# Continuous-filter graph convolution with bucketed edge messages and node update

A Trainium2 kernel in raw Bass, and a series of changes to it. Each change is traced through the code, then its result is given.

The kernel goes through the edges in units of 512, one unit a beat, with four tiles of 128 lanes to a unit. TensorE computes the filter network and the target features, VectorE marks each edge's bucket in `onehot`, and `rank` accumulates in `p_pos` how many earlier edges fell into each bucket, from which `places` and `row_numbers` derive a row for every message. GpSimd scatters the messages to `sorted_rows` in DRAM, and the bucket rows are loaded again and summed by matmuls into node aggregates, which feed the output layers. The engines run the same beats with different lags, and counting semaphores such as `s_hot`, `s_rank`, `s_place` and `s_idx`, raised once per unit, order the ring slots and PSUM buffers.

## The inputs

The reference program's inputs, by name, type and shape:

~~~text
x: float32 [12500, 128]
src: int32 [400000]
dst: int32 [400000]
edge_attr_20: float32 [400000, 20]
edge_weight: float32 [400000]
L0_gnn_W_in2f: float32 [128, 128]
L0_gnn_W_f1: float32 [128, 20]
L0_gnn_b_f1: float32 [128]
L0_gnn_W_f2: float32 [128, 128]
L0_gnn_b_f2: float32 [128]
L0_gnn_W_o1: float32 [128, 128]
L0_gnn_b_o1: float32 [128]
L0_gnn_W_o2: float32 [128, 128]
L0_gnn_b_o2: float32 [128]
~~~

## The kernel

This version passes the check below. Parts that the changes do not touch are left out, as marked.

~~~python
import numpy as np
import concourse.bass as bass
from concourse import mybir
from contextlib import ExitStack
F32, BF16, I32, U16 = mybir.dt.float32, mybir.dt.bfloat16, mybir.dt.int32, mybir.dt.uint16
ALU = mybir.AluOpType
ACT = mybir.ActivationFunctionType
AX = mybir.AxisListType
LANES = 128
TILES_U = 4
UNIT = LANES * TILES_U
UNITS_P = 2
PAIR = UNIT * UNITS_P
TILES_P = TILES_U * UNITS_P
BODY = 4
DEEP = 7
PARTS = 3
WINDOW = LANES
BANK = 512
NODE_P = 112
NODE_G = 4
GROUP = NODE_G * NODE_P
H_TILES = 4
H_GROUP = H_TILES * LANES
H_AHEAD = 2
H_DEEP = 3
H_SQRT = 26
H_FROM = 30
H_STORE = 8
H_LAND = 21
H_ONE = 2
H_STATS = 2
CHUNK = 112
BUCKETS = 112
SIZES = [112, 112, 112, 112, 80, 80, 56, 40, 40, 40]
TILES_R = [5, 5, 5, 5, 4, 4, 3, 2, 2, 2]
LOOPED = 4
TOGETHER = {5: 1, 4: 2, 3: 2, 2: 4, 1: 4}
CAP_T = 5
CAP = CAP_T * LANES
SPACE = CAP + LANES
FILLED = 384
BUFS = 3
SEG_LAG = 8
PEEL = 3
PEEL_FIRST = 21
PREP_FIRST = 60
RING = 4
SEGS = 4
SLOT_T = 8
TAIL_MORE = 7
LOADS_AT = 1
LOADS_EVERY = 4
SMU_S = 2.5 * 0.99 * 2 ** 0.5
SMU_W = 0.99 / SMU_S
SMU_L = 0.01 / SMU_W
EPS = 1e-5
class Count:
    def __init__(self, base, per_iter=0, i=None):
        self.base, self.per_iter, self.i = base, per_iter, i
    def value(self, times=1, plus=0):
        fixed = self.base * times + plus
        return fixed if self.i is None else self.i * (self.per_iter * times) + fixed
    def over(self, ways):
        return Count(self.base // ways, self.per_iter // ways, self.i)
def wait_for(eng, sem, at, times=1, plus=0):
    v = at.value(times, plus)
    if at.i is None and v <= 0:
        return
    eng.wait_ge(sem, v)
def build(nc, n_nodes, n_edges, n_real, F, R, t):
# ... lines 72 to 83 left out
    spray = full_lanes // 16 * 16
    n_h = -(-n_nodes // H_GROUP)
    h_rows = n_h * H_GROUP
    h_full = n_nodes // LANES
    h_rest_rows = n_nodes - h_full * LANES
    assert h_rows >= n_nodes + WINDOW - 1
    x_chunks = [(0, 1), (1, H_AHEAD)] + [(g, min(g + 4, n_h)) for g in range(H_AHEAD, n_h, 4)]
    chunk_of = [next(k for k, (lo, hi) in enumerate(x_chunks) if lo <= g < hi) for g in range(n_h)]
    r_tiles = CHUNK * TILES_U
    real_tiles = -(-n_real // LANES)
    PREPS = 12
    ROW = F + 1
    buf_rows = BUCKETS * SPACE
# ... lines 97 to 101 left out
    for r in range(rounds):
        some = TOGETHER[TILES_R[r]]
        per = BUCKETS // some
        span = SIZES[r + 1] - (SEG_LAG if r + 2 == rounds else 0) if r + 1 < rounds else per
        for j in range(per):
            at = starts[r + 1] + SEG_LAG + j * span // per
            items_of.setdefault(at, []).append((r, j))
        first_item.append(first_item[r] + per)
        first_sum.append(first_sum[r] + (per // 2 if some == 1 else per))
    h3 = nc.dram_tensor("h3", [h_rows, PARTS * F], BF16, kind="Internal")
    ends16 = nc.dram_tensor("ends16", [1, n_edges], U16, kind="Internal")
    reach_dram = nc.dram_tensor("reach_dram", [chunks, CHUNK], F32, kind="Internal")
    sorted_rows = nc.dram_tensor("sorted_rows", [BUFS * buf_rows, ROW], F32, kind="Internal")
    ctx = ExitStack()
    with ctx:
        def sb(name, shape, dt=F32, stack=ctx):
            return stack.enter_context(nc.sbuf_tensor(name, shape, dt))
        def ps(name, shape, dt=F32):
            return ctx.enter_context(nc.psum_tensor(name, shape, dt))
        def sem(name):
            return ctx.enter_context(nc.semaphore(name))
# ... lines 123 to 173 left out
        hg = sb("hg", [LANES, 2, TILES_U, F])
        msg = sb("msg", [LANES, RING, TILES_U, ROW])
        row_idx = sb("row_idx", [LANES, RING, TILES_U], I32)
        place = sb("place", [LANES, 2, TILES_U])
        place_max = sb("place_max", [LANES, RING, TILES_U])
        start_at = sb("start_at", [LANES, RING, TILES_U])
        onehot = sb("onehot", [LANES, RING, TILES_U, BUCKETS], BF16)
        product = sb("product", [LANES, TILES_U, BUCKETS], BF16)
        stats = sb("stats", [LANES, 2, H_TILES, 6])
        mean_var = sb("mean_var", [LANES, n_h * H_TILES, 2])
        rstd = sb("rstd", [LANES, n_h * H_TILES])
        shift = sb("shift", [LANES, n_h * H_TILES])
        with ExitStack() as ahead_only:
            x_all = sb("x_all", [LANES, n_h * H_TILES, F], F32, ahead_only)
            hn = sb("hn", [LANES, 2, H_TILES, F], F32, ahead_only)
            hT = sb("hT", [F, 2, H_TILES, LANES], F32, ahead_only)
# ... lines 190 to 244 left out
        s_ends = [sem(f"s_ends{q}") for q in range(2)]
        s_win = [sem(f"s_win{q}") for q in range(2)]
        s_scat = [sem(f"s_scat{k}") for k in range(RING)]
        s_segld = [sem(f"s_segld{k}") for k in range(SEGS)]
        s_z, s_gelu, s_smu, s_w, s_pick, s_ph, s_hg, s_prod, s_turn, s_msg, s_key = (
            sem(n) for n in ("s_z", "s_gelu", "s_smu", "s_w", "s_pick", "s_ph", "s_hg", "s_prod", "s_turn", "s_msg", "s_key"))
        s_hot, s_rank, s_place, s_idx, s_total, s_count = (
            sem(n) for n in ("s_hot", "s_rank", "s_place", "s_idx", "s_total", "s_count"))
        s_seghot, s_seg, s_agg = sem("s_seghot"), sem("s_seg"), sem("s_agg")
        g_ld, g_win, g_z, g_gelu, g_smu, g_w, g_ph, g_hg, g_msg, g_keyed, g_hot, g_seg, g_agg, g_clear = (
            sem(n) for n in ("g_ld", "g_win", "g_z", "g_gelu", "g_smu", "g_w", "g_ph", "g_hg", "g_msg", "g_keyed", "g_hot",
                             "g_seg", "g_agg", "g_clear"))
        s_xb = sem("s_xb")
        s_xl = [sem(f"s_xl{b}") for b in range(DEEP)]
        s_u, s_oe, s_os, s_om, s_of = (sem(n) for n in ("s_u", "s_oe", "s_os", "s_om", "s_of"))
        s_out = [sem(f"s_out{b}") for b in range(DEEP)]
        N_LD = 5
# ... lines 262 to 271 left out
        def h_bank(g):
            return p_seg[1][:, :].rearrange("p (k n) -> p k n", k=H_TILES)
        def peel(rnd):
            return PEEL_FIRST if rnd == 0 else PEEL if rnd < LOOPED else SIZES[rnd] // BODY
        def h_ready(p):
            return 1 if p < H_ONE else min(n_h, H_AHEAD + max(0, p - H_LAND))
        def h_at(st, lag):
            at = st.c - H_FROM - lag
            if st.i is not None or st.rnd > 0 or at < 0 or at % 2:
                return None
            g = H_AHEAD + at // 2
            return g if g < n_h else None
# ... lines 284 to 301 left out
        class Beat:
            def __init__(self, rnd, i, c):
                self.rnd, self.i, self.c = rnd, i, c
            def first(self, back):
                return starts[self.rnd] + self.c - back
            def has(self, back=0):
                return self.i is not None or 0 <= self.first(back) < n_units
            def at(self, back=0):
                return Count(self.first(back), BODY if self.i is not None else 0, self.i)
            def pair(self, back=0):
                return Count(self.first(back) // 2, BODY // 2 if self.i is not None else 0, self.i)
            def rnd_of(self, back=0):
                return self.rnd if self.first(back) >= starts[self.rnd] or self.i is not None else self.rnd - 1
            def opens(self, back=0):
                return self.i is None and self.has(back) and self.first(back) in starts
            def chunk(self, back=0):
                return self.first(back) // CHUNK if self.i is None and self.has(back) and self.first(back) % CHUNK == 0 else None
            def q(self, back=0):
                return (self.c - back) // 2 % 2
            def v(self, back=0):
                return (self.c - back) % 2
            def ring(self, back=0):
                return (self.c - back) % RING
            def items(self, back=0):
                if self.i is None:
                    return [Item(r, j) for r, j in items_of.get(self.first(back), ())]
                return [Item(self.rnd - 1, self.c - SEG_LAG - back, self.i, BODY)] if self.rnd > 0 else []
            def group(self, back=0):
                g = self.first(back) - n_units - SEG_LAG
                return g if self.i is None and 0 <= g < n_groups else None
        def beats(eng, step, tail=True):
            for rnd in range(rounds):
                for c in range(BODY * peel(rnd)):
# ... lines 335 to 341 left out
        def stored(slot, units):
            return sum(min(TILES_U, max(0, real_tiles - n * TILES_U)) for n in range(slot, units, RING))
# ... lines 344 to 350 left out
        def _(sp):
            def load_x(k):
                lo, hi = (g * H_TILES for g in x_chunks[k])
                if hi <= h_full:
                    sp.dma_start(x_all[:, lo:hi, :], x_view[:, lo:hi, :]).then_inc(s_x[k], 16)
                else:
                    sp.wait_ge(s_xpad, 1)
                    sp.dma_start(x_all[:, lo:h_full, :], x_view[:, lo:h_full, :]).then_inc(s_x[k], 16)
                    sp.dma_start(x_all[0:h_rest_rows, h_full, :], t["x"][h_full * LANES:n_nodes, :]).then_inc(s_x[k], 16)
            def load_attr(p, q):
                wait_for(sp, s_z, p, 2, -2)
                sp.sem_inc(s_carry, 1)
                sp.dma_start(attr[0:R, q, :], t["attrT"][:, bass.ds(p.value() * PAIR, PAIR)]).then_inc(s_attr[q], 16)
            def load_ends(p, q):
                if p.i is None and 2 * p.base % CHUNK == 0:
                    sp.wait_ge(s_e16[2 * p.base // CHUNK], 16)
                wait_for(sp, s_pick, p, 2, -2)
                sp.sem_inc(s_carry, 1)
                sp.dma_start(ends[:, q, :], ends16[:, bass.ds(p.value() * PAIR, PAIR)].to_broadcast([LANES, PAIR])
                             ).then_inc(s_ends[q], 16)
            def store_first(g):
                sp.wait_ge(s_h2, g + 1)
                sp.dma_start(h3_view[:, g * H_TILES:(g + 1) * H_TILES, :],
                             h_parts[:, g % H_DEEP, :, :, :].rearrange("p n s f -> p n (s f)")).then_inc(s_hst[g % H_DEEP], 16)
# ... lines 375 to 384 left out
            sp.dma_start(w_f2[:, :], t["w_f2T"]).then_inc(s_w_f2, 16)
            sp.dma_start(bias_w[:, :], t["biases"][0, 0, :].unsqueeze(1)).then_inc(s_w_f2, 16)
            load_ends(Count(0), 0)
            sp.dma_start(unit_first[:, :], t["unit_first"]).then_inc(s_firsts, 16)
            load_attr(Count(1), 1)
            load_ends(Count(1), 1)
            load_x(2)
            for dst, src in ((w_o1[:, :], t["w_o1T"]), (w_o2[:, :], t["w_o2T"]),
                             (bias_o1[:, :], t["biases"][0, 1, :].unsqueeze(1)),
                             (bias_o2[:, :], t["biases"][0, 2, :].partition_broadcast(NODE_P)),
                             (bias_f2[:, :], t["biases"][0, 0, :].partition_broadcast(LANES))):
                sp.dma_start(dst, src).then_inc(s_ld, 16)
            sp.wait_ge(s_first, 16)
            store_first(0)
            def load_pair(p, q):
                if p.i is not None or p.base >= 2:
                    load_attr(p, q)
                    load_ends(p, q)
                if p.i is None and p.base == H_ONE:
                    store_first(1)
                first = sp.value_load(win_first[0:1, bass.ds(p.value(), 1)], min_val=0, max_val=n_nodes - 1)
                if p.i is None:
                    ready = h_ready(p.base)
                    for b in range(H_DEEP):
                        sp.wait_ge(s_hst[b], 16 * ((ready + H_DEEP - 1 - b) // H_DEEP))
                wait_for(sp, s_ph, p, 2, -2)
                sp.sem_inc(s_carry, 1)
                sp.dma_start(win[:, q, :], h3[bass.ds(first, WINDOW), :]).then_inc(s_win[q], 16)
            def load_buckets(it):
                if it.x.i is None and it.x.base == first_item[it.rnd]:
                    for k in range(RING):
                        sp.wait_ge(s_scat[k], 16 * stored(k, starts[it.rnd + 1]))
                    for b in range(H_DEEP):
                        sp.wait_ge(s_hst[b], 16 * ((n_h + H_DEEP - 1 - b) // H_DEEP))
                wait_for(sp, s_seg, it.x, 1, 1 - SEGS)
                sp.sem_inc(s_carry, 1)
                rows = bucket_rows[it.rnd % BUFS][bass.ds(it.bucket, it.some), 0:it.tiles * LANES, :]
                sp.dma_start(seg[:, it.slot, 0:it.some * it.tiles, :].rearrange("p (l n) f -> p l (n f)", l=it.some),
                             rows.rearrange("l (p n) f -> p l (n f)", n=it.tiles)).then_inc(s_segld[it.slot], 16)
            def step(st):
                if st.has() and st.v() == 0:
                    load_pair(st.pair(), st.q())
                if st.rnd == 0 and st.i is None and st.c % 2 and st.c // 2 + 3 < len(x_chunks):
                    load_x(st.c // 2 + 3)
                for it in st.items(-1):
                    load_buckets(it)
                if st.i is None and st.rnd == chunks and st.c == 0:
                    sp.wait_ge(s_prep, PREPS * chunks)
                    for q in range(chunks):
                        sp.dma_start(reach_dram[q, :].unsqueeze(1), unit_reach[:, q:q + 1]).then_inc(s_reach, 16)
                    sp.wait_ge(s_reach, 16 * chunks)
                    sp.dma_start(all_reach[:, :, :], reach_dram[:, :].unsqueeze(0)).then_inc(s_reach_ld, 16)
                if st.i is None and st.rnd == rounds - 2 and st.c % LOADS_EVERY == 0 and st.c // LOADS_EVERY < DEEP:
                    node_loads(st.c // LOADS_EVERY, 0)
                if st.group(LOADS_AT) is not None and st.group(LOADS_AT) >= DEEP:
                    node_loads(st.group(LOADS_AT), 0)
            def node_loads(g, turn):
                deep, before = g % DEEP, turn * (n_groups // DEEP) + g // DEEP
                sp.wait_ge(s_out[deep], 48 * before)
                rows = slice(g * NODE_G, (g + 1) * NODE_G)
                for lo, hi in lots:
# ... lines 446 to 454 left out
            def everywhere():
                sp.wait_ge(s_z, n_units)
                sp.wait_ge(s_ph, n_units)
                with sp.Fori(0, n_units) as u:
                    sp.wait_ge(g_msg, u)
# ... lines 460 to 467 left out
        def _(pool):
# ... lines 469 to 486 left out
            for m in (ident, ident_bf):
                pool.affine_select(out=m[:, :], in_=m[:, :], compare_op=ALU.not_equal, fill=1.0, base=0,
                                   pattern=[[-1, LANES]], channel_multiplier=1).then_inc(s_pool, 1)
            pool.affine_select(out=before[:, :], in_=before[:, :], compare_op=ALU.is_gt, fill=0.0, base=0,
                               pattern=[[1, LANES]], channel_multiplier=-1).then_inc(s_pool2, 1)
            pool.affine_select(out=not_before[:, :], in_=not_before[:, :], compare_op=ALU.is_ge, fill=0.0, base=0,
                               pattern=[[-1, LANES]], channel_multiplier=1).then_inc(s_pool2, 1)
            def scatter(n, slot, tiles=TILES_U):
                wait_for(pool, s_idx, n, 1, 1)
                wait_for(pool, s_key, n, 1, 1)
                wait_for(pool, s_msg, n, 1, 1)
                if n.i is not None or n.base + 3 <= n_units:
                    wait_for(pool, s_w, n, 1, 3)
                else:
                    pool.wait_ge(s_w, n_units)
                pool.sem_inc(s_go, 1)
                for k in range(tiles):
                    pool.indirect_dma_start(out=sorted_rows[:, :],
                                            out_offset=bass.IndirectOffsetOnAxis(ap=row_idx[:, slot, k:k + 1], axis=0),
                                            in_=msg[:, slot, k, :], in_offset=None).then_inc(s_scat[slot], 16)
            def step(st):
                if st.opens(2) and st.has(2):
                    if 0 < st.rnd_of(2) < BUFS:
                        pool.wait_ge(s_zero[st.rnd_of(2)], 16 * BUCKETS)
                    if st.rnd_of(2) >= BUFS:
                        pool.wait_ge(s_seg, first_item[st.rnd_of(2) - BUFS + 1])
                if st.i is None and st.rnd == 0 and st.c == mid_step:
                    pool.wait_ge(s_zero[0], 16 * BUCKETS)
                if st.has(2):
                    n = st.at(2)
                    scatter(n, st.ring(2), TILES_U if n.i is not None else max(0, min(TILES_U, real_tiles - n.base * TILES_U)))
            def add_bias(g, turn):
                deep, times = g % DEEP, turn * (n_groups // DEEP) + g // DEEP + 1
                pool.wait_ge(s_xl[deep], 48 * times)
                pool.tensor_tensor(x_out[:, deep, :, :], x_out[:, deep, :, :], bias_o2[:, :].unsqueeze(1).to_broadcast([NODE_P, NODE_G, F]),
                                   ALU.add).then_inc(s_xb, 1)
            beats(pool, step, tail=False)
            for g in range(n_groups):
                add_bias(g, 0)
            def everywhere():
                rows = seg[:, :, :, :].rearrange("p a b c -> p (a b c)").bitcast(BF16)[:, 0:TILES_U * PARTS * F].rearrange(
                    "p (k f) -> p k f", k=TILES_U)
                pool.wait_ge(s_seg, first_item[rounds])
                with pool.Fori(0, n_units) as u:
                    pool.wait_ge(g_ld, u * 32 + 32)
# ... lines 532 to 540 left out
        def _(act):
            def load_round(r):
                act.dma_start(dst_i[:, :], t["dst_unit"][r * CHUNK:(r + 1) * CHUNK, :]).then_inc(s_dst, 16)
                act.dma_start(src_i[:, :], t["src_col"][:, r * r_tiles:(r + 1) * r_tiles]).then_inc(s_src, 16)
# ... lines 545 to 557 left out
            def normalize(g):
                act.wait_ge(s_shift, min(g, H_AHEAD) + 1)
                if g >= 2:
                    act.wait_ge(s_hT, g - 1)
# ... lines 562 to 571 left out
            def first_part(g):
                act.wait_ge(s_hm, g + 1)
                if g >= H_DEEP:
                    act.wait_ge(s_hst[g % H_DEEP], 16 * (g // H_DEEP))
                act.copy(h_parts[:, g % H_DEEP, :, 0, :], h_bank(g)[:, :, :]).then_inc(s_h0, 1)
            def second_part(g):
                act.wait_ge(s_hr, g + 1)
                act.copy(h_parts[:, g % H_DEEP, :, 1, :], h_rest[:, :, :]).then_inc(s_h1, 1)
# ... lines 580 to 583 left out
            def fill(b, bucket):
                rows = sorted_rows[bass.ds(b * buf_rows + bucket * SPACE + FILLED, fill_rows), :]
                act.dma_start(rows.rearrange("(p n) f -> p (n f)", p=LANES), zero_rows[:, :]).then_inc(s_zero[b], 16)
# ... lines 587 to 605 left out
            def keys(n, slot, rnd):
                wait_for(act, s_scat[slot], n.over(RING), 16 * TILES_U)
                act.activation(msg[:, slot, :, F], node_p[:, bass.ds(n.value(TILES_U), TILES_U)], ACT.Copy,
                               bias=float(LANES * (rnd + 1))).then_inc(s_key, 1)
# ... lines 610 to 613 left out
            def weigh(n, slot):
                wait_for(act, s_turn, n, 1, 1)
                wait_for(act, s_scat[slot], n.over(RING), 16 * TILES_U)
                for k in range(TILES_U):
                    last = act.activation(msg[:, slot, k, 0:F], p_m[:, k, :], ACT.Copy, scale=weight[:, bass.ds(n.value(TILES_U, k), 1)])
                last.then_inc(s_msg, 1)
            def limits(n, slot, rnd):
                wait_for(act, s_idx, n, 1, 1 - RING)
                tiles = bass.ds(n.value(TILES_U), TILES_U)
                act.activation(place_max[:, slot, :], node_l[:, tiles], ACT.Identity, scale=float(SPACE), bias=last_row[:, rnd:rnd + 1])
                act.activation(start_at[:, slot, :], earlier[:, tiles], ACT.Copy).then_inc(s_limit, 1)
            def step(st):
                if st.rnd == 0 and st.i is None and st.c == 0:
                    gelu_of(st.at(), st.v())
                    act.wait_ge(s_last, 1)
                    act.wait_ge(s_prep, PREPS - 1)
                    limits(st.at(), st.ring(), st.rnd)
                    return
                if st.rnd == 0 and st.i is None and st.c == 1:
                    take_targets(st.at(1), st.v(1))
                    gelu_of(st.at(), st.v())
                    limits(st.at(), st.ring(), st.rnd)
                    transposed(1)
                    for k in range(4):
                        fill(0, k)
                    return
                if st.rnd == 0 and st.i is None and st.c == 4:
                    act.wait_ge(s_prep, PREPS)
                    load_round(1)
                if st.has(0):
                    gelu_of(st.at(), st.v())
                if st.i is None and st.rnd == 0 and st.c == H_SQRT:
                    deviations(H_AHEAD, n_h)
                if h_at(st, 0) is not None:
                    normalize(h_at(st, 0))
# ... lines 649 to 673 left out
                if st.has(2):
                    keys(st.at(2), st.ring(2), st.rnd_of(2))
                    weigh(st.at(2), st.ring(2))
                if st.has(1):
                    take_targets(st.at(1), st.v(1))
                if st.has(0):
                    if st.chunk() is not None:
                        act.wait_ge(s_prep, PREPS * (st.chunk() + 1))
                    limits(st.at(), st.ring(), st.rnd)
                if st.rnd == 0 and st.i is None and st.c == 2:
                    first_part(1)
                if st.rnd == 0 and st.i is None and st.c == 3:
                    second_part(1)
                if st.group(2) is not None:
                    hidden_out(st.group(2), 0)
                if st.group(6) is not None:
                    node_stores(st.group(6), 0)
            def hidden_out(g, turn):
                b, n = g % 2, turn * n_groups + g
                act.wait_ge(s_u, n + 1)
                if n > 1:
                    act.wait_ge(s_os, n - 1)
                inner = p_u[b][:, :, :].rearrange("p a n -> p (a n)")[:, 0:GROUP]
                act.activation(hid_gelu[:, b, :], inner, ACT.Gelu, scale=SMU_S, bias=bias_gelu[:, :])
                act.activation(hid_lin[:, b, :], inner, ACT.Identity, scale=SMU_L, bias=bias_lin[:, :]).then_inc(s_oe, 1)
# ... lines 699 to 724 left out
        def _(dve):
# ... lines 726 to 730 left out
            def node_stats(g):
                dve.wait_ge(s_x[chunk_of[g]], 32 if x_chunks[chunk_of[g]][1] * H_TILES > h_full else 16)
                if g >= 2:
                    dve.wait_ge(s_ag, g - 1)
# ... lines 735 to 751 left out
            def rest_of_h(g):
                dve.wait_ge(s_h0, g + 1)
                if g >= 1:
                    dve.wait_ge(s_h2, g)
                dve.tensor_tensor(h_rest[:, :, :], h_bank(g)[:, :, :],
                                  h_parts[:, g % H_DEEP, :, 0, :], ALU.subtract).then_inc(s_hr, 1)
            def third_part(g):
                dve.wait_ge(s_h1, g + 1)
                dve.tensor_tensor(h_parts[:, g % H_DEEP, :, 2, :], h_rest[:, :, :], h_parts[:, g % H_DEEP, :, 1, :], ALU.subtract).then_inc(s_h2, 1)
# ... lines 761 to 821 left out
            dve.wait_ge(s_firsts, 32)
            dve.tensor_scalar(win_row[:, :], win_i[:, :], lane[:, :], None, ALU.add).then_inc(s_win_row, 1)
            dve.tensor_copy(unit_low[:, :], unit_first[:, :]).then_inc(s_low, 1)
            prepare(0, 7)
            dve.wait_ge(s_win_row, 1)
            dve.wait_ge(s_iota, 1)
            def rest_of_first():
                for r in range(rounds):
                    last = dve.tensor_scalar(last_row[:, r:r + 1], lane[:, :], float(LANES * TILES_R[r] + r % BUFS * buf_rows), None, ALU.add)
                last.then_inc(s_last, 1)
                for k in range(8, PREPS - 1):
                    prepare(0, k)
# ... lines 834 to 845 left out
            def smu(n, v):
                wait_for(dve, s_gelu, n, 1, 1)
                wait_for(dve, s_w, n, 1, -1)
                dve.scalar_tensor_tensor(act1[:, v, :], p_z[:, :], SMU_L, gelu[:, v, :], ALU.mult, ALU.add).then_inc(s_smu, 1)
            def pick_target(n, p, q, v):
                wait_for(dve, s_ph, n, 1, -1)
                dve.tensor_scalar(pick[:, v, :], ends[:, q, v * UNIT:(v + 1) * UNIT], win_row[:, bass.ds(p.value(), 1)], None,
                                  ALU.is_equal).then_inc(s_pick, 1)
            def bucket_of(n, slot):
                wait_for(dve, s_rank, n, 1, 2 - RING)
                dve.tensor_tensor(onehot[:, slot, :, :], p_iota[:, 0:BUCKETS].unsqueeze(1).to_broadcast([LANES, TILES_U, BUCKETS]),
                                  node_l[:, bass.ds(n.value(TILES_U), TILES_U)].unsqueeze(2).to_broadcast([LANES, TILES_U, BUCKETS]),
                                  ALU.is_equal).then_inc(s_hot, 1)
            def product_of(n, v):
                wait_for(dve, s_hg, n, 1, 1)
                wait_for(dve, s_w, n, 1, 1)
                dve.scalar_tensor_tensor(hg[:, v, :, :], p_w[:, :, :], bias_w[:, :], hg[:, v, :, :], ALU.add, ALU.mult
                                         ).then_inc(s_prod, 1)
            def places(n, v, slot, half):
                wait_for(dve, s_rank, n, 1, 1)
                wait_for(dve, s_idx, n, 1, -1)
                wait_for(dve, s_limit, n, 1, 1)
                for k in range(TILES_U):
                    last = dve.tensor_tensor_reduce(out=product[:, k, :], in0=onehot[:, slot, k, :], in1=p_pos[:, 0:BUCKETS],
                                                    scale=1.0, scalar=start_at[:, slot, k:k + 1], op0=ALU.mult, op1=ALU.add,
                                                    accum_out=place[:, v, k:k + 1])
                if half:
                    last = dve.scalar_tensor_tensor(counts[:, rounds, :], p_pos[0:1, 0:BUCKETS], float(CAP - FILLED), seed_row[:, 0, :],
                                                    ALU.add, ALU.subtract)
                last.then_inc(s_place, 1)
            def row_numbers(n, v, slot):
                wait_for(dve, s_place, n, 1, 1)
                wait_for(dve, s_scat[slot], n.over(RING), 16 * TILES_U)
                dve.tensor_tensor(row_idx[:, slot, :], place[:, v, :], place_max[:, slot, :], ALU.min).then_inc(s_idx, 1)
            def totals(rnd):
                dve.wait_ge(s_total, rnd + 1)
                if rnd < BUFS:
                    dve.tensor_tensor(counts[:, rnd, :], p_pos[0:1, 0:BUCKETS], seed_row[:, rnd % BUFS, :], ALU.subtract).then_inc(s_count, 1)
                else:
                    dve.scalar_tensor_tensor(counts[:, rnd, :], p_pos[0:1, 0:BUCKETS],
                                             float((CAP + FILLED) // 2 + (CAP - FILLED) // 2 - LANES * TILES_R[rnd]),
                                             seed_row[:, rnd % BUFS, :], ALU.add, ALU.subtract).then_inc(s_count, 1)
            def bucket_hot(it):
                wait_for(dve, s_segld[it.slot], it.x.over(SEGS), 16, 16)
# ... lines 890 to 895 left out
            def gather_sum(it):
# ... lines 897 to 902 left out
                else:
                    dve.tensor_tensor(rows, rows, new, ALU.add).then_inc(s_agg, 1)
            def step(st):
                if st.has() and st.v() == 0:
                    wait_for(dve, s_ends[st.q()], st.pair().over(2), 16, 16)
                for it in st.items():
                    bucket_hot(it)
                if st.rnd == 0 and st.i is None and st.c == 0:
                    dve.wait_ge(s_prep, 4)
                    smu(st.at(), st.v())
                    bucket_of(st.at(), st.ring())
                    pick_target(st.at(), st.pair(), st.q(), st.v())
                    rest_of_first()
                    return
                if st.rnd == 0 and st.i is None and st.c == 1:
                    places(st.at(1), st.v(1), st.ring(1), False)
                    row_numbers(st.at(1), st.v(1), st.ring(1))
                    product_of(st.at(1), st.v(1))
                    smu(st.at(), st.v())
                    pick_target(st.at(), st.pair(), st.q(), st.v())
                    bucket_of(st.at(), st.ring())
                    return
                if st.chunk() is not None:
                    dve.wait_ge(s_prep, PREPS * (st.chunk() + 1))
                if st.has():
                    smu(st.at(), st.v())
                    pick_target(st.at(), st.pair(), st.q(), st.v())
                    bucket_of(st.at(), st.ring())
                if st.i is None and st.c == 1 and st.rnd >= 1:
                    totals(st.rnd - 1)
                if st.has(1):
                    places(st.at(1), st.v(1), st.ring(1), st.i is None and st.rnd == 0 and st.c == mid_step + 1)
                for it in st.items(1):
                    if it.closes:
                        gather_sum(it)
                if st.has(1):
                    row_numbers(st.at(1), st.v(1), st.ring(1))
                    product_of(st.at(1), st.v(1))
                if st.rnd == 0 and st.i is None and st.c == 2:
                    rest_of_h(1)
                if st.rnd == 0 and st.i is None and st.c == 3:
                    third_part(1)
                    dve.wait_ge(s_low, 1)
                    prepare(0, PREPS - 1)
                if st.rnd == 0 and st.i is None and st.c == H_STATS + 3:
                    set_limits()
                if st.rnd == 0 and st.i is None and st.c == H_STATS + 4:
                    set_seeds()
                if stats_at(st, 0) is not None:
                    node_stats(stats_at(st, 0))
                if stats_at(st, 1) is not None:
                    node_moments(stats_at(st, 1))
                if st.i is None and st.rnd == 0 and st.c == H_SQRT + 1:
                    node_scale(H_AHEAD, n_h, H_AHEAD + 1)
                if st.i is None and st.rnd == 0 and st.c == H_SQRT + 2:
# ... lines 958 to 970 left out
            def check():
                most = (CAP - FILLED) / 2
                dve.wait_ge(s_count, rounds)
                dve.wait_ge(s_reach_ld, 16)
                dve.tensor_reduce(reach[:, 1:2], all_reach[:, :, :].rearrange("p r l -> p (r l)"), axis=AX.X, op=ALU.max)
# ... lines 976 to 983 left out
            def smu_out(g, turn):
                b, n = g % 2, turn * n_groups + g
                dve.wait_ge(s_oe, n + 1)
                if n > 1:
                    dve.wait_ge(s_om, n - 1)
                dve.tensor_tensor(hid[:, b, :], hid_gelu[:, b, :], hid_lin[:, b, :], ALU.add).then_inc(s_os, 1)
            def output(g, turn):
                b, deep, n = g % 2, g % DEEP, turn * n_groups + g
                dve.wait_ge(s_om, n + 1)
                dve.wait_ge(s_xb, n + 1)
                dve.tensor_tensor(x_out[:, deep, :, :], p_out[b][0:NODE_P, :].rearrange("p (k n) -> p k n", k=NODE_G),
                                  x_out[:, deep, :, :], ALU.add).then_inc(s_of, 1)
            beats(dve, step)
            def everywhere():
                dve.memset(agg[:, :, :], 0.0).then_inc(g_clear, 1)
                dve.wait_ge(g_clear, 1)
                with dve.Fori(0, n_units) as u:
                    dve.wait_ge(g_gelu, u + 1)
                    dve.scalar_tensor_tensor(act1[:, 0, :], p_z[:, :], SMU_L, gelu[:, 0, :], ALU.mult, ALU.add).then_inc(g_smu, 1)
                    dve.tensor_scalar(g_p1[:, :], node_p[:, bass.ds(u * TILES_U, TILES_U)], 1.0, None, ALU.add)
                    dve.wait_ge(g_w, u + 1)
# ... lines 1005 to 1007 left out
                    for l in range(BUCKETS):
# ... lines 1009 to 1015 left out
                        dve.wait_ge(g_seg, u * BUCKETS + (l + 1))
                        dve.tensor_tensor(agg[:, l, :], agg[:, l, :], p_seg[0][:, 0:NODE_P], ALU.add).then_inc(g_agg, 1)
                for g in range(n_groups + 1):
                    if g < n_groups:
# ... lines 1020 to 1024 left out
        def _(pe):
            pe.wait_ge(s_pool, 4)
            def transpose_nodes(g):
                pe.wait_ge(s_hn, g + 1)
                if g >= 1:
                    pe.wait_ge(s_hTs, g)
                for k in range(H_TILES):
                    last = pe.transpose(p_seg[0][:, k * LANES:(k + 1) * LANES], hn[:, g % 2, k, :], ident[:, :])
                last.then_inc(s_hT, 1)
            def first_layer(g):
                pe.wait_ge(s_hTs, g + 1)
                if g >= 1:
                    pe.wait_ge(s_hr, g)
                for k in range(H_TILES):
                    last = pe.matmul(h_bank(g)[:, k, :], hT[:, g % 2, k, :], w_in[:, :], start=True, stop=True)
                last.then_inc(s_hm, 1)
# ... lines 1041 to 1045 left out
            def filter1(n, p, q, v):
                if v == 0:
                    wait_for(pe, s_attr[q], p.over(2), 16, 16)
                wait_for(pe, s_smu, n)
                pe.matmul(p_z[:, :], w_f1[:, :], attr[:, q, v * UNIT:(v + 1) * UNIT], start=True, stop=True).then_inc(s_z, 1)
            def filter2(n, v):
                wait_for(pe, s_smu, n, 1, 1)
                wait_for(pe, s_prod, n)
                pe.matmul(p_w[:, :, :].rearrange("f k e -> f (k e)"), w_f2[:, :], act1[:, v, :], start=True, stop=True).then_inc(s_w, 1)
            def turn(n, v):
                wait_for(pe, s_prod, n, 1, 1)
# ... lines 1057 to 1060 left out
            def targets(n, p, q, v):
                if v == 0:
                    wait_for(pe, s_win[q], p.over(2), 16, 16)
                wait_for(pe, s_pick, n, 1, 1)
                wait_for(pe, s_hg, n)
                for part in range(PARTS):
                    last = pe.matmul(p_h[:, :, :].rearrange("f k e -> f (k e)"), win[:, q, part * F:(part + 1) * F], pick[:, v, :],
                                     start=(part == 0), stop=(part == PARTS - 1))
                last.then_inc(s_ph, 1)
            def counted(slot, rnd):
                for k in range(TILES_U):
                    last = pe.matmul(p_pos[:, 0:BUCKETS], not_before[:, :], onehot[:, slot, k, :], start=False, stop=False,
                                     skip_group_check=True)
                return last
            def rank(n, slot, rnd, opens):
                wait_for(pe, s_hot, n, 1, 1)
                wait_for(pe, s_place, n)
                if opens:
                    if rnd > 0:
                        counted((slot - 1) % RING, rnd - 1).then_inc(s_total, 1)
                        pe.wait_ge(s_count, rnd)
                    pe.matmul(p_pos[:, 0:BUCKETS], step_rows[:, :], seeds[:, rnd % BUFS, :], start=True, stop=False,
                              skip_group_check=True)
                else:
                    counted((slot - 1) % RING, rnd)
                for k in range(TILES_U):
                    last = pe.matmul(p_pos[:, 0:BUCKETS], before[:, :], onehot[:, slot, k, :], start=False, stop=False,
                                     skip_group_check=True)
                last.then_inc(s_rank, 1)
            def bucket_sum(it):
                wait_for(pe, s_segld[it.slot], it.x.over(SEGS), 16, 16)
                wait_for(pe, s_seghot, it.x, 1, 1)
                if it.opens:
                    wait_for(pe, s_agg, it.n, 1, -1)
                for l in range(it.some):
                    out = p_seg[it.bank][:, it.col + l * NODE_P:it.col + (l + 1) * NODE_P]
                    for k in range(it.tiles):
                        last = pe.matmul(out, seg[:, it.slot, l * it.tiles + k, 0:F], seg_hot[:, it.slot, l * it.tiles + k, :],
                                         start=(k == 0), stop=(k == it.tiles - 1))
                last.then_inc(s_seg, 1)
            def hidden(g, turn):
                b, n = g % 2, turn * n_groups + g
                if turn == 0:
                    pe.wait_ge(s_agg, first_sum[rounds - 1] + g + 1)
                if n > 1:
                    pe.wait_ge(s_oe, n - 1)
                pe.matmul(p_u[b][:, :, :].rearrange("p a n -> p (a n)")[:, 0:GROUP], w_o1[:, :],
                          agg[:, g * NODE_G:(g + 1) * NODE_G, :], start=True, stop=True).then_inc(s_u, 1)
            def last_layer(g, turn):
                b, n = g % 2, turn * n_groups + g
# ... lines 1111 to 1117 left out
            def step(st):
                if st.rnd == 0 and st.i is None and st.c == 1:
                    pe.wait_ge(s_scaled, 1)
                    filter2(st.at(1), st.v(1))
                    pe.wait_ge(s_pool2, 2)
                    pe.wait_ge(s_seeds, 1)
                    rank(st.at(1), st.ring(1), st.rnd_of(1), st.opens(1))
                    targets(st.at(1), st.pair(1), st.q(1), st.v(1))
                    filter1(st.at(), st.pair(), st.q(), st.v())
                    transpose_nodes(1)
                    return
                if st.rnd == rounds - 1 and st.c == 0:
                    pe.wait_ge(s_ld, 16 * N_LD)
                    pe.wait_ge(s_scaled_out, 1)
                if st.has():
                    filter1(st.at(), st.pair(), st.q(), st.v())
                for it in st.items(1):
                    bucket_sum(it)
                if st.has(2):
                    turn(st.at(2), st.v(2))
                if st.has(1):
                    rank(st.at(1), st.ring(1), st.rnd_of(1), st.opens(1))
                    targets(st.at(1), st.pair(1), st.q(1), st.v(1))
                    filter2(st.at(1), st.v(1))
                if st.rnd == 0 and st.i is None and st.c == 2:
                    first_layer(1)
                if h_at(st, 1) is not None:
                    transpose_nodes(h_at(st, 1))
                if h_at(st, 3) is not None:
                    first_layer(h_at(st, 3))
                if st.i is None and st.rnd == rounds and st.c == 1:
                    pe.wait_ge(s_place, n_units)
                    counted((n_units - 1) % RING, rounds - 1).then_inc(s_total, 1)
                if st.group(2) is not None:
                    hidden(st.group(2), 0)
                if st.group(4) is not None:
                    last_layer(st.group(4), 0)
            beats(pe, step)
            def everywhere():
# ... lines 1157 to 1159 left out
                with pe.Fori(0, n_units) as u:
                    pe.wait_ge(g_ld, u * 32 + 32)
                    pe.matmul(p_z[:, :], w_f1[:, :], attr[:, 0, 0:UNIT], start=True, stop=True).then_inc(g_z, 1)
                    pe.wait_ge(g_win, u * (16 * TILES_U) + 16 * TILES_U)
                    for k in range(TILES_U):
# ... lines 1165 to 1175 left out
                    for l in range(BUCKETS):
# ... lines 1177 to 1180 left out
                        last.then_inc(g_seg, 1)
                pe.wait_ge(g_agg, n_units * BUCKETS)
                for g in range(n_groups + 1):
                    if g < n_groups:
# ... lines 1185 to 1188 left out
def kernel(**inputs):
# ... lines 1190 to 1200 left out
    def col(a):
        return np.ascontiguousarray(a.reshape(-1, LANES).T)
# ... lines 1203 to 1224 left out
    t = {k: nc.dram_tensor(f"in_{k}", a.shape, mybir.dt.from_np(a.dtype), kind="ExternalInput").ap()
         for k, a in arrays.items()}
    t["out"] = nc.dram_tensor("out", (n_nodes, F), F32, kind="ExternalOutput").ap()
# ... lines 1228 to 1231 left out
~~~

## The check

Each version is built for the chip and then run in the instruction-level simulator with its race detector on. The run must end, and the outputs must be finite and agree with the reference within bounds. A version can fail by a data race (a PSUM bank conflict among them), a semaphore race, a deadlock, NaN or inf, wrong values, a read of memory that it has not written, or a refusal by the build. The simulator fills memory that was never written with NaN and refuses most reads of bytes that still belong to an earlier tile.

## Change 1, to the kernel above

~~~diff
--- before.py
+++ after.py
@@ -179,6 +179,8 @@
         start_at = sb("start_at", [LANES, RING, TILES_U])
         onehot = sb("onehot", [LANES, RING, TILES_U, BUCKETS], BF16)
         product = sb("product", [LANES, TILES_U, BUCKETS], BF16)
+        pair_hot = sb("pair_hot", [LANES, 2, BUCKETS], BF16)
+        unit_hot = sb("unit_hot", [LANES, RING, BUCKETS], BF16)
         stats = sb("stats", [LANES, 2, H_TILES, 6])
         mean_var = sb("mean_var", [LANES, n_h * H_TILES, 2])
         rstd = sb("rstd", [LANES, n_h * H_TILES])
@@ -248,8 +250,8 @@
         s_segld = [sem(f"s_segld{k}") for k in range(SEGS)]
         s_z, s_gelu, s_smu, s_w, s_pick, s_ph, s_hg, s_prod, s_turn, s_msg, s_key = (
             sem(n) for n in ("s_z", "s_gelu", "s_smu", "s_w", "s_pick", "s_ph", "s_hg", "s_prod", "s_turn", "s_msg", "s_key"))
-        s_hot, s_rank, s_place, s_idx, s_total, s_count = (
-            sem(n) for n in ("s_hot", "s_rank", "s_place", "s_idx", "s_total", "s_count"))
+        s_hot, s_pair, s_units, s_rank, s_place, s_idx, s_total, s_count = (
+            sem(n) for n in ("s_hot", "s_pair", "s_units", "s_rank", "s_place", "s_idx", "s_total", "s_count"))
         s_seghot, s_seg, s_agg = sem("s_seghot"), sem("s_seg"), sem("s_agg")
         g_ld, g_win, g_z, g_gelu, g_smu, g_w, g_ph, g_hg, g_msg, g_keyed, g_hot, g_seg, g_agg, g_clear = (
             sem(n) for n in ("g_ld", "g_win", "g_z", "g_gelu", "g_smu", "g_w", "g_ph", "g_hg", "g_msg", "g_keyed", "g_hot",
@@ -856,6 +858,12 @@
                 dve.tensor_tensor(onehot[:, slot, :, :], p_iota[:, 0:BUCKETS].unsqueeze(1).to_broadcast([LANES, TILES_U, BUCKETS]),
                                   node_l[:, bass.ds(n.value(TILES_U), TILES_U)].unsqueeze(2).to_broadcast([LANES, TILES_U, BUCKETS]),
                                   ALU.is_equal).then_inc(s_hot, 1)
+            def units_of(n, slot):
+                wait_for(dve, s_hot, n, 1, 1)
+                dve.tensor_tensor(pair_hot[:, :, :], onehot[:, slot, 0:2, :], onehot[:, slot, 2:4, :], ALU.add).then_inc(s_pair, 1)
+                wait_for(dve, s_pair, n, 1, 1)
+                wait_for(dve, s_rank, n, 1, 2 - RING)
+                dve.tensor_tensor(unit_hot[:, slot, :], pair_hot[:, 0, :], pair_hot[:, 1, :], ALU.add).then_inc(s_units, 1)
             def product_of(n, v):
                 wait_for(dve, s_hg, n, 1, 1)
                 wait_for(dve, s_w, n, 1, 1)
@@ -911,6 +919,7 @@
                     dve.wait_ge(s_prep, 4)
                     smu(st.at(), st.v())
                     bucket_of(st.at(), st.ring())
+                    units_of(st.at(), st.ring())
                     pick_target(st.at(), st.pair(), st.q(), st.v())
                     rest_of_first()
                     return
@@ -921,6 +930,7 @@
                     smu(st.at(), st.v())
                     pick_target(st.at(), st.pair(), st.q(), st.v())
                     bucket_of(st.at(), st.ring())
+                    units_of(st.at(), st.ring())
                     return
                 if st.chunk() is not None:
                     dve.wait_ge(s_prep, PREPS * (st.chunk() + 1))
@@ -928,6 +938,7 @@
                     smu(st.at(), st.v())
                     pick_target(st.at(), st.pair(), st.q(), st.v())
                     bucket_of(st.at(), st.ring())
+                    units_of(st.at(), st.ring())
                 if st.i is None and st.c == 1 and st.rnd >= 1:
                     totals(st.rnd - 1)
                 if st.has(1):
~~~

The change adds the buffers `pair_hot` and `unit_hot` and a Vector engine function `units_of`, which sums the four tiles of each `onehot` slot in two additions after `bucket_of`. Two things are to be checked: whether `pair_hot`, a single buffer, is written and read in order from unit to unit, and whether the `s_rank` wait in `units_of` is right for reusing a `unit_hot` slot.

Each of the three call sites puts `units_of` directly behind `bucket_of`, which raises `s_hot` once per unit. For unit n the first addition waits for `s_hot` at n+1, fills `pair_hot` and raises `s_pair`; the second waits for `s_pair` at n+1 before it reads. That wait is needed, because the Trainium skill ("VectorE: DVE Perf Modes") says program order does not make a same-engine read-after-write safe. The next write of `pair_hot` waits for `s_hot` at n+2, raised by a `bucket_of` queued behind unit n's second addition in a strict FIFO. One buffer is therefore enough.

The slot wait is `wait_for(dve, s_rank, n, 1, 2 - RING)`, a value of n-2. For units 0 to 2 it is at most 0 and `wait_for` returns; unit 4, back in slot 0, needs 2. `bucket_of` has just waited for that same value, so this wait cannot park the queue on anything new, and `s_hot` and `s_pair` are raised by earlier instructions of the same queue. The diff introduces `unit_hot` and shows one access to it, this write, always on VectorE, while the matmuls keep reading `onehot`. Reuse is ordered and the counts are untouched.

Verdict: it passes the check.

Result: the version passed the check.

## Change 2, on top of change 1

~~~diff
--- before.py
+++ after.py
@@ -1079,12 +1079,10 @@
                                      start=(part == 0), stop=(part == PARTS - 1))
                 last.then_inc(s_ph, 1)
             def counted(slot, rnd):
-                for k in range(TILES_U):
-                    last = pe.matmul(p_pos[:, 0:BUCKETS], not_before[:, :], onehot[:, slot, k, :], start=False, stop=False,
-                                     skip_group_check=True)
-                return last
+                return pe.matmul(p_pos[:, 0:BUCKETS], not_before[:, :], unit_hot[:, slot, :], start=False, stop=False,
+                                 skip_group_check=True)
             def rank(n, slot, rnd, opens):
-                wait_for(pe, s_hot, n, 1, 1)
+                wait_for(pe, s_units, n, 1, 1)
                 wait_for(pe, s_place, n)
                 if opens:
                     if rnd > 0:
~~~

The change makes `counted` issue one matmul on `unit_hot` instead of four on the tiles of `onehot`, and makes `rank` wait on `s_units` instead of `s_hot`. Two things are to be checked: whether the `s_units` wait in `rank` also covers the `onehot` tiles its `before` matmuls still read, and whether a `unit_hot` slot stays intact until the later `counted` has read it.

`units_of` for unit n waits for `s_hot` at n+1, adds the `onehot` tiles into `pair_hot`, waits for `s_pair` at n+1, and only then issues the addition that raises `s_units`. When `rank` sees `s_units` at n+1, `bucket_of` for unit n has therefore completed as well. The one wait covers the four `onehot` tiles of the `before` matmuls and the `unit_hot` slot.

Unit n's `unit_hot` slot is read by `counted((slot - 1) % RING, ...)` inside `rank` of unit n+1, on both branches ahead of the matmul that raises `s_rank`. The slot is rewritten by `units_of` of unit n+4, which waits for `s_rank` at n+4+2-4 = n+2, the increment of that same `rank`. The Trainium skill ("TensorE: Matmul & The Clock Gate") states that matmuls complete in program order, so `counted` has finished by then. The closing `counted` reads unit `n_units - 1`, which no unit follows. No circle arises either: `units_of` n stands directly behind `bucket_of` n, which `rank` n needed already, and its `s_rank` wait, for `rank` n-3, is the one that `bucket_of` n has passed. The counts stay the same, because `not_before` applied to the sum of the four 0-or-1 tiles, at most 4 and exact in BF16, is the sum of the four products.

Verdict: it passes the check.

Result: the version passed the check.

## Change 3, on top of change 1

~~~diff
--- before.py
+++ after.py
@@ -1094,10 +1094,8 @@
                               skip_group_check=True)
                 else:
                     counted((slot - 1) % RING, rnd)
-                for k in range(TILES_U):
-                    last = pe.matmul(p_pos[:, 0:BUCKETS], before[:, :], onehot[:, slot, k, :], start=False, stop=False,
-                                     skip_group_check=True)
-                last.then_inc(s_rank, 1)
+                pe.matmul(p_pos[:, 0:BUCKETS], before[:, :], unit_hot[:, slot, :], start=False, stop=False,
+                          skip_group_check=True).then_inc(s_rank, 1)
             def bucket_sum(it):
                 wait_for(pe, s_segld[it.slot], it.x.over(SEGS), 16, 16)
                 wait_for(pe, s_seghot, it.x, 1, 1)
~~~

The change replaces the four `before` matmuls in `rank` by one matmul on `unit_hot`, while `counted` goes on reading `onehot`. Two things are to be checked: whether `p_pos` receives the same counts from the summed tiles as from the four separate ones, and whether the semaphore that `rank` waits on is raised only after `units_of` has written the `unit_hot` slot.

`unit_hot` holds the sum of four 0-or-1 tiles, at most 4 and exact in BF16, and the matmul is linear with FP32 accumulation. A finished slot thus gives `p_pos` the same counts as four separate products, and `counted` still adds from `onehot`. The first place holds for a finished slot.

`rank` waits with `wait_for(pe, s_hot, n, 1, 1)`. `s_hot` is raised by `bucket_of`, which stands ahead of both additions in `units_of`; the increment that marks the slot written is `s_units`, and `rank` does not wait on it. For unit 0, `s_hot` reaches 1, the `s_place` wait is for 0 and returns, the seed matmul runs, and the next matmul reads `unit_hot` slot 0. VectorE may still be at the first addition or at `s_pair`. From the other side, the `s_rank` wait in `units_of` is for 0+2-4 = -2 and returns too. Nothing orders the matmul's read and the second addition's write of `unit_hot` in either direction. It is a data race, and the matmul can consume a slot never written.

Verdict: it fails with a data race.

Result: the version failed with a data race.

~~~text
RaceCondition: Single-core race (core 0)
WRITE(unit_hot) without proper synchronization with prior op READ(unit_hot) which is PE instruction #12, but this WRITE is only synchronized with PE instructions through #9.
Prior Instruction I-42197 :  PE Matmult out=[dt.float32@p_pos_set:[[512, 128], [1, 112]]] in=[dt.bfloat16@unit_hot_set:[[448, 128], [1, 112]], dt.bfloat16@before_set:[[128, 128], [1, 128]]] start_tensor_calc=False stop_tensor_calc=False tile_size=(128, 128) tile_position=(0, 0)  update:S[s_rank]++1
Current Instruction I-26103 : DVE TensorTensor wait:S[s_pair]>=1 out=[dt.bfloat16@unit_hot_set:[[448, 128], [1, 112]]] in=[dt.bfloat16@pair_hot_set:[[224, 128], [1, 112]], dt.bfloat16@pair_hot_set+112:[[224, 128], [1, 112]]] op=AluOpType.add  update:S[s_units]++1
~~~
